# A change to a kernel

A Trainium2 kernel in Tile for eight cores. Each change is traced through the code before it is run; then its result is given, and at the end why.

## The inputs

From the reference program:

~~~python
kernel_name = 'mk_adj_seq_d1_adj_r2_a7f8b7'
~~~

The reference program's inputs, by name, type and shape, before any split over the cores:

~~~text
x: bfloat16 [8, 1024, 256]
adj: bfloat16 [8, 1024, 1024]
L0_gnn_Wq: bfloat16 [256, 256]
L0_gnn_bq: bfloat16 [256]
L0_gnn_Wk: bfloat16 [256, 256]
L0_gnn_bk: bfloat16 [256]
L0_gnn_Wv: bfloat16 [256, 256]
L0_gnn_bv: bfloat16 [256]
L0_gnn_Wo: bfloat16 [256, 256]
L0_gnn_bo: bfloat16 [256]
L0_gnn_gamma: bfloat16 [256]
L0_gnn_beta: bfloat16 [256]
~~~

## The kernel

This version passes the check below.

~~~python
import math
import concourse.bass as bass
from concourse import mybir
from concourse.libnrt import PhysicalAddress, get_dma_mask_from_physical
from concourse.masks import make_identity
BF = mybir.dt.bfloat16
F32 = mybir.dt.float32
AF = mybir.ActivationFunctionType
OP = mybir.AluOpType
N, D, H, DK = 1024, 256, 8, 32
NT = N // 128
NCH = 4
QT_PER = NT // NCH
SCALE = 1.0 / math.sqrt(DK)
def input_shard_spec():
    b = ("core_a", "core_b", "hbm")
    return {"x": (b, None, None), "adj": (b, None, None)}
def kernel(tc, ins, outs):
    nc = tc.nc
    x, adj, out = ins["x"][:, :, :], ins["adj"][:, :, :], outs[0][:, :, :]
    W = {k: ins["L0_gnn_W" + k][:, :] for k in "qkvo"}
    B = {k: ins["L0_gnn_b" + k][:] for k in "qkvo"}
    with (
        tc.tile_pool(name="const", bufs=1) as cp,
        tc.tile_pool(name="work", bufs=3) as wp,
        tc.tile_pool(name="small", bufs=4) as sp,
        tc.tile_pool(name="ps_s", bufs=2, space=bass.MemoryType.PSUM) as ps_s,
        tc.tile_pool(name="ps_o", bufs=2, space=bass.MemoryType.PSUM) as ps_o,
        tc.tile_pool(name="ps_m", bufs=2, space=bass.MemoryType.PSUM) as ps_m,
    ):
        xs = cp.tile([128, NT, D], BF, name="xs")
        xr = x[0].rearrange("(p t) d -> p t d", t=NT)
        nc.sync.dma_start(xs[:, 0:4, :], xr[:, 0:4, :])
        nc.scalar.dma_start(xs[:, 4:8, :], xr[:, 4:8, :])
        wn = {}
        for k, eng in zip("qkvo", (nc.sync, nc.scalar, nc.sync, nc.scalar)):
            wn[k] = cp.tile([128, 2, D], BF, name=f"wn_{k}")
            eng.dma_start(wn[k][:], W[k].rearrange("(a p) d -> p a d", p=128))
        bqk = cp.tile([128, 2, 2], BF, name="bqk")
        nc.gpsimd.dma_start(bqk[:, 0, :], B["q"].rearrange("(g p) -> p g", p=128))
        nc.gpsimd.dma_start(bqk[:, 1, :], B["k"].rearrange("(g p) -> p g", p=128))
        brow = cp.tile([1, 2, D], BF, name="brow")
        nc.gpsimd.dma_start(brow[:, 0, :], B["v"].unsqueeze(0))
        nc.gpsimd.dma_start(brow[:, 1, :], B["o"].unsqueeze(0))
        gb = cp.tile([128, 2, D], BF, name="gb")
        nc.gpsimd.dma_start(gb[:, 0, :], ins["L0_gnn_gamma"][:].unsqueeze(0).to_broadcast([128, D]))
        nc.gpsimd.dma_start(gb[:, 1, :], ins["L0_gnn_beta"][:].unsqueeze(0).to_broadcast([128, D]))
        ar = adj[0].rearrange("(p t) k -> p t k", t=NT)
        adjn = []
        for c in range(NCH):
            a = cp.tile([128, QT_PER, N], BF, name=f"adjn{c}")
            adjn.append(a)
            for t in range(QT_PER):
                (nc.sync if t == 0 else nc.scalar).dma_start(a[:, t, :], ar[:, c * QT_PER + t, :])
        ident = cp.tile([128, 128], BF, name="ident")
        make_identity(nc, ident[:])
        ones = cp.tile([1, 128], BF, name="ones")
        nc.vector.memset(ones[:], 1.0)
        mhalf = cp.tile([128, QT_PER], F32, name="mhalf")
        nc.vector.memset(mhalf[:], -0.5)
        v_sb = cp.tile([128, NT, H, DK + 1], BF, name="v_sb")
        nc.gpsimd.memset(v_sb[:], 1.0)
        wT = {}
        for k in "qkvo":
            wT[k] = cp.tile([128, 2, D], BF, name=f"wT_{k}")
        def weight_transpose(k):
            pt = ps_m.tile([128, 2, D], BF, name="m_ps", tag="m")
            for a in range(2):
                for b in range(2):
                    nc.tensor.transpose(
                        pt[:, a, b * 128 : (b + 1) * 128], wn[k][:, b, a * 128 : (a + 1) * 128], ident[:]
                    )
            nc.vector.tensor_copy(wT[k][:], pt[:])
        xT = cp.tile([128, 2, N], BF, name="xT")
        for half in range(2):
            pt = ps_m.tile([128, 2, 512], BF, name="m_ps", tag="m")
            for a in range(2):
                for i in range(4):
                    nc.tensor.transpose(
                        pt[:, a, i * 128 : (i + 1) * 128],
                        xs[:, half * 4 + i, a * 128 : (a + 1) * 128],
                        ident[:],
                    )
            nc.vector.tensor_copy(xT[:, :, half * 512 : (half + 1) * 512], pt[:])
        for k in "qk":
            weight_transpose(k)
        qkT = [cp.tile([128, 2, N], BF, name=f"qkT{i}") for i in range(2)]
        for g in range(2):
            for i, k in enumerate("qk"):
                pp = ps_s.tile([128, 2, 512], F32, name="s_ps", tag="s")
                for half in range(2):
                    for a in range(2):
                        nc.tensor.matmul(
                            pp[:, half, :],
                            wT[k][:, a, g * 128 : (g + 1) * 128],
                            xT[:, a, half * 512 : (half + 1) * 512],
                            start=(a == 0),
                            stop=(a == 1),
                        )
                dst = qkT[i][:, g, :].rearrange("p (h f) -> p h f", h=2)
                if i == 0:
                    nc.vector.tensor_scalar(dst, pp[:], bqk[:, i, g : g + 1], None, op0=OP.add)
                else:
                    nc.vector.tensor_scalar(dst, pp[:], bqk[:, i, g : g + 1], None, op0=OP.add)
        weight_transpose("v")
        for tp in range(4):
            pv = ps_o.tile([128, 2, D], F32, name="o_ps", tag="o")
            for j in range(2):
                t = tp * 2 + j
                for a in range(2):
                    nc.tensor.matmul(
                        pv[:, j, :], xT[:, a, t * 128 : (t + 1) * 128], wT["v"][:, a, :], start=(a == 0), stop=False
                    )
                nc.tensor.matmul(pv[:, j, :], ones[:], brow[:, 0, :], start=False, stop=True)
            nc.scalar.copy(
                v_sb[:, tp * 2 : tp * 2 + 2, :, 0:DK], pv[:].rearrange("p t (h d) -> p t h d", h=H)
            )
        weight_transpose("o")
        adjT = [cp.tile([128, NT, QT_PER, 128], BF, name=f"adjT{c}") for c in range(NCH)]
        def adj_part(c, hf):
            pt = ps_m.tile([128, 4, QT_PER, 128], BF, name="m_ps", tag="m")
            src = adjn[c][:].rearrange("p t (k j) -> p t j k", j=NT)
            for j in range(4):
                for t in range(QT_PER):
                    nc.tensor.transpose(pt[:, j, t, :], src[:, t, hf * 4 + j, :], ident[:])
            nc.vector.tensor_scalar(adjT[c][:, hf * 4 : hf * 4 + 4, :, :], pt[:], 1e-8, None, op0=OP.max)
        onat = [cp.tile([128, QT_PER, D], BF, name=f"onat{c}") for c in range(NCH)]
        ysb = [cp.tile([128, QT_PER, D], BF, name=f"ysb{c}") for c in range(NCH)]
        recv = [cp.tile([128, 8, QT_PER * D], BF, name=f"recv{c}") for c in range(NCH)]
        outv = out.rearrange("r (p t) d -> p r t d", t=NT)
        def tail(c):
            oT = sp.tile([128, 2, QT_PER, 128], BF, name="oT")
            pt = ps_m.tile([128, 2, QT_PER, 128], BF, name="m_ps", tag="m")
            for t in range(QT_PER):
                for a in range(2):
                    nc.tensor.transpose(pt[:, a, t, :], onat[c][:, t, a * 128 : (a + 1) * 128], ident[:])
            nc.vector.tensor_copy(oT[:], pt[:])
            py = ps_m.tile([128, QT_PER, D], F32, name="m_ps", tag="m")
            for t in range(QT_PER):
                nc.tensor.matmul(py[:, t, :], ident[:], xs[:, c * QT_PER + t, :], start=True, stop=False)
                nc.tensor.matmul(py[:, t, :], ones[:], brow[:, 1, :], start=False, stop=False)
                for a in range(2):
                    nc.tensor.matmul(py[:, t, :], oT[:, a, t, :], wT["o"][:, a, :], start=False, stop=(a == 1))
            st = sp.tile([128, QT_PER, 6], F32, name="st")
            mv = sp.tile([128, QT_PER, 2], F32, name="mv")
            rs = sp.tile([128, QT_PER], F32, name="rs")
            for t in range(QT_PER):
                nc.vector.bn_stats(st[:, t, :], py[:, t, :])
                nc.vector.bn_aggr(mv[:, t, :], st[:, t, :])
            nc.gpsimd.tensor_scalar(rs[:], mv[:, :, 1], 1e-5, None, op0=OP.add)
            nc.gpsimd.tensor_tensor(rs[:], rs[:], mhalf[:], op=OP.pow)
            z = sp.tile([128, QT_PER, D], BF, name="z")
            for t in range(QT_PER):
                nc.vector.tensor_scalar(
                    z[:, t, :], py[:, t, :], mv[:, t, 0:1], rs[:, t : t + 1], op0=OP.subtract, op1=OP.mult
                )
            nc.vector.tensor_tensor(z[:], z[:], gb[:, 0:1, :].to_broadcast([128, QT_PER, D]), op=OP.mult)
            nc.vector.tensor_tensor(ysb[c][:], z[:], gb[:, 1:2, :].to_broadcast([128, QT_PER, D]), op=OP.add)
        with tc.collective(
            replica_groups=[list(range(8))], shared_outs=[r[:] for r in recv], sems=NCH
        ) as cc:
            def exchange(c):
                for arm in tc.SwitchCoreId([mybir.EngineType.Pool, mybir.EngineType.SP], n=128):
                    me = arm.logical % 8
                    zero = next(
                        PhysicalAddress.from_phys(k)
                        for k in range(int(arm) // 8 * 8, int(arm) // 8 * 8 + 8)
                        if LOGICAL[k] % 8 == 0
                    )
                    if me:
                        cc.remote_dma(
                            recv[c][:, me, :],
                            ysb[c][:].rearrange("p t d -> p (t d)"),
                            remote_sem=cc.sems[c],
                            pid=zero.pnc,
                            routing_id=zero.rid,
                            dma_engine_mask=get_dma_mask_from_physical(arm.pa.phys, zero.phys),
                        )
                    else:
                        base = int(arm) // 8 * 8
                        total = sum(
                            bin(get_dma_mask_from_physical(k, zero.phys)).count("1")
                            for k in range(base, base + 8)
                            if k != zero.phys
                        )
                        if c == 0:
                            cc.wait_entry_barrier(synchronizes=[recv[0][:]])
                        cc.wait_inc(cc.sems[c], total, acquire=[recv[c][:]])
                        nc.sync.dma_start(
                            outv[:, 0, c * QT_PER : (c + 1) * QT_PER, :], ysb[c][:]
                        )
                        nc.sync.dma_start(
                            outv[:, 1:8, c * QT_PER : (c + 1) * QT_PER, :],
                            recv[c][:, 1:8, :].rearrange("p r (t d) -> p r t d", t=QT_PER),
                        )
            units = [(c, g, pr, kp) for c in range(NCH) for g in range(2) for pr in range(2) for kp in range(4)]
            sps, pms, ops = {}, {}, {}
            def score(i):
                c, g, pr, kp = units[i]
                s = ps_s.tile([128, 2, 2, 256], F32, name="s_ps", tag="s")
                for k2 in range(2):
                    for h in range(2):
                        r = (pr * 2 + h) * DK
                        kt = kp * 2 + k2
                        nc.tensor.matmul(
                            s[:, h, k2, :],
                            qkT[1][r : r + DK, g, kt * 128 : (kt + 1) * 128],
                            qkT[0][r : r + DK, g, c * 256 : (c + 1) * 256],
                            start=True,
                            stop=True,
                        )
                sps[i] = s
            def soft(i):
                c, g, pr, kp = units[i]
                pe = wp.tile([128, 2, 512], BF, name="pe")
                nc.scalar.activation(pe[:], sps.pop(i)[:].rearrange("p h k q -> p h (k q)"), AF.Exp, scale=SCALE)
                pm = wp.tile([128, 2, 2, QT_PER, 128], BF, name="pm")
                nc.vector.tensor_tensor(
                    pm[:].rearrange("p h k t q -> p h (k t q)"),
                    pe[:],
                    adjT[c][:, kp * 2 : kp * 2 + 2, :, :]
                    .rearrange("p k t q -> p (k t q)")
                    .unsqueeze(1)
                    .to_broadcast([128, 2, 512]),
                    op=OP.mult,
                )
                pms[i] = pm
            def pv(i):
                c, g, pr, kp = units[i]
                if pr == 0 and kp == 0:
                    ops[c, g] = ps_o.tile([128, QT_PER, 4, DK + 1], F32, name="o_ps", tag="o")
                o, pm = ops[c, g], pms.pop(i)
                for k2 in range(2):
                    for h in range(2):
                        for t in range(QT_PER):
                            first = pr == 0 and kp == 0 and k2 == 0 and h == 0 and t == 0
                            last = pr == 1 and kp == 3 and k2 == 1 and h == 1 and t == QT_PER - 1
                            nc.tensor.matmul(
                                o[:, t, pr * 2 + h, :],
                                pm[:, h, k2, t, :],
                                v_sb[:, kp * 2 + k2, g * 4 + pr * 2 + h, :],
                                start=first,
                                stop=last,
                                skip_group_check=True,
                            )
                if pr == 1 and kp == 3:
                    rc = sp.tile([128, QT_PER, 4, 1], F32, name="rc")
                    nc.vector.reciprocal(rc[:], o[:, :, :, DK : DK + 1])
                    nc.vector.tensor_tensor(
                        onat[c][:, :, g * 128 : (g + 1) * 128].rearrange("p t (h d) -> p t h d", h=4),
                        o[:, :, :, 0:DK],
                        rc[:].to_broadcast([128, QT_PER, 4, DK]),
                        op=OP.mult,
                    )
            adj_part(0, 0)
            adj_part(0, 1)
            score(0)
            score(1)
            n = len(units)
            for i in range(n):
                c, r = divmod(i, 16)
                soft(i)
                if i + 2 < n:
                    score(i + 2)
                if i >= 1:
                    pv(i - 1)
                if c + 1 < NCH and r in (8, 12):
                    adj_part(c + 1, (r - 8) // 4)
                if c and r == 3:
                    tail(c - 1)
                if c and r == 7:
                    exchange(c - 1)
            pv(n - 1)
            tail(NCH - 1)
            exchange(NCH - 1)
def _logical():
    from concourse.libnrt import ArmIdentity
    return [ArmIdentity(k, n=128).logical for k in range(128)]
LOGICAL = _logical()
~~~

## The check

Each version is built for the chip and then run in the instruction-level simulator with its race detector on. The run must end, and the outputs must be finite and agree with the reference within bounds. A version can fail by a data race, a semaphore race, a deadlock, NaN or inf, wrong values, a read of memory that it has not written, or a refusal by the build. The simulator fills memory that was never written with NaN and refuses most reads of bytes that still belong to an earlier tile. Tile gives a tile its slot at its first write; tiles of one tag take their slots in the order in which the code first writes them, while other ready work may be reordered; a deadlock over slots is found when the kernel is built. The race detector takes semaphore waits and drains, with what follows from them, as order. Queue order serves between TensorE's matmuls and transposes, except in the row-tile case below; on another engine it does not order a compute instruction's write after an earlier compute instruction's read, whatever the distance. It also counts as data races, when nothing orders them, two engines on one PSUM bank and 32-partition quadrant, reads included; two matmuls from different row tiles of one tiling mode into one bank and quadrant; and two Pool instructions in which different Q7 cores both read or both write the same 16 partitions, the cores being counted from each operand's start partition. A wait on an engine's compute instruction covers its earlier compute instructions. Most reads of SBUF or PSUM bytes last written under another tensor's name are refused, padding included.

## Change 1, to the kernel above

~~~diff
--- before.py
+++ after.py
@@ -1,7 +1,7 @@
 import math
 import concourse.bass as bass
 from concourse import mybir
-from concourse.libnrt import PhysicalAddress, get_dma_mask_from_physical
+from concourse.libnrt import ArmIdentity, PhysicalAddress, get_dma_mask_from_physical
 from concourse.masks import make_identity
 BF = mybir.dt.bfloat16
 F32 = mybir.dt.float32
@@ -9,9 +9,9 @@
 OP = mybir.AluOpType
 N, D, H, DK = 1024, 256, 8, 32
 NT = N // 128
-NCH = 4
-QT_PER = NT // NCH
+CH = [(0, 2), (2, 2), (4, 2), (6, 1), (7, 1)]
 SCALE = 1.0 / math.sqrt(DK)
+LOGICAL = [ArmIdentity(k, n=128).logical for k in range(128)]
 def input_shard_spec():
     b = ("core_a", "core_b", "hbm")
     return {"x": (b, None, None), "adj": (b, None, None)}
@@ -22,151 +22,183 @@
     B = {k: ins["L0_gnn_b" + k][:] for k in "qkvo"}
     with (
         tc.tile_pool(name="const", bufs=1) as cp,
-        tc.tile_pool(name="work", bufs=3) as wp,
-        tc.tile_pool(name="small", bufs=4) as sp,
-        tc.tile_pool(name="ps_s", bufs=2, space=bass.MemoryType.PSUM) as ps_s,
-        tc.tile_pool(name="ps_o", bufs=2, space=bass.MemoryType.PSUM) as ps_o,
-        tc.tile_pool(name="ps_m", bufs=2, space=bass.MemoryType.PSUM) as ps_m,
+        tc.tile_pool(name="work", bufs=4) as wp,
+        tc.tile_pool(name="small", bufs=3) as sp,
+        tc.tile_pool(name="ps_s", bufs=3, space=bass.MemoryType.PSUM) as ps_s,
+        tc.tile_pool(name="ps_o", bufs=1, space=bass.MemoryType.PSUM) as ps_o,
+        tc.tile_pool(name="ps_m", bufs=1, space=bass.MemoryType.PSUM) as ps_m,
     ):
-        xs = cp.tile([128, NT, D], BF, name="xs")
+        ident = cp.tile([128, 128], BF, name="ident")
+        make_identity(nc, ident[:])
         xr = x[0].rearrange("(p t) d -> p t d", t=NT)
-        nc.sync.dma_start(xs[:, 0:4, :], xr[:, 0:4, :])
-        nc.scalar.dma_start(xs[:, 4:8, :], xr[:, 4:8, :])
-        wn = {}
-        for k, eng in zip("qkvo", (nc.sync, nc.scalar, nc.sync, nc.scalar)):
-            wn[k] = cp.tile([128, 2, D], BF, name=f"wn_{k}")
+        ar = adj[0].rearrange("(p t) k -> p t k", t=NT)
+        xs = [cp.tile([128, 2, D], BF, name=f"xs{i}") for i in range(4)]
+        wn = {k: cp.tile([128, 2, D], BF, name=f"wn_{k}") for k in "qkvo"}
+        adjn = [cp.tile([128, nt, N], BF, name=f"adjn{c}") for c, (_, nt) in enumerate(CH)]
+        b8 = cp.tile([6, 128], BF, name="b8")
+        bo = cp.tile([1, D], BF, name="bo")
+        gb = cp.tile([128, 2, D], BF, name="gb")
+        def load_x(eng, i):
+            eng.dma_start(xs[i][:], xr[:, 2 * i : 2 * i + 2, :])
+        def load_w(eng, k):
             eng.dma_start(wn[k][:], W[k].rearrange("(a p) d -> p a d", p=128))
-        bqk = cp.tile([128, 2, 2], BF, name="bqk")
-        nc.gpsimd.dma_start(bqk[:, 0, :], B["q"].rearrange("(g p) -> p g", p=128))
-        nc.gpsimd.dma_start(bqk[:, 1, :], B["k"].rearrange("(g p) -> p g", p=128))
-        brow = cp.tile([1, 2, D], BF, name="brow")
-        nc.gpsimd.dma_start(brow[:, 0, :], B["v"].unsqueeze(0))
-        nc.gpsimd.dma_start(brow[:, 1, :], B["o"].unsqueeze(0))
-        gb = cp.tile([128, 2, D], BF, name="gb")
+        def load_adj(eng, c):
+            t0, nt = CH[c]
+            eng.dma_start(adjn[c][:], ar[:, t0 : t0 + nt, :])
+        load_x(nc.sync, 0)
+        load_w(nc.scalar, "k")
+        load_w(nc.sync, "q")
+        nc.scalar.dma_start(b8[0:2, :], B["q"].rearrange("(g p) -> g p", p=128))
+        nc.scalar.dma_start(b8[2:4, :], B["k"].rearrange("(g p) -> g p", p=128))
+        load_x(nc.sync, 1)
+        load_adj(nc.sync, 0)
+        load_w(nc.scalar, "v")
+        load_x(nc.sync, 2)
+        load_x(nc.sync, 3)
+        load_adj(nc.sync, 1)
+        nc.gpsimd.dma_start(b8[4:6, :], B["v"].rearrange("(g p) -> g p", p=128))
+        load_w(nc.sync, "o")
+        nc.gpsimd.dma_start(bo[:], B["o"].unsqueeze(0))
         nc.gpsimd.dma_start(gb[:, 0, :], ins["L0_gnn_gamma"][:].unsqueeze(0).to_broadcast([128, D]))
         nc.gpsimd.dma_start(gb[:, 1, :], ins["L0_gnn_beta"][:].unsqueeze(0).to_broadcast([128, D]))
-        ar = adj[0].rearrange("(p t) k -> p t k", t=NT)
-        adjn = []
-        for c in range(NCH):
-            a = cp.tile([128, QT_PER, N], BF, name=f"adjn{c}")
-            adjn.append(a)
-            for t in range(QT_PER):
-                (nc.sync if t == 0 else nc.scalar).dma_start(a[:, t, :], ar[:, c * QT_PER + t, :])
-        ident = cp.tile([128, 128], BF, name="ident")
-        make_identity(nc, ident[:])
-        ones = cp.tile([1, 128], BF, name="ones")
-        nc.vector.memset(ones[:], 1.0)
-        mhalf = cp.tile([128, QT_PER], F32, name="mhalf")
+        for c in range(2, len(CH)):
+            load_adj(nc.sync, c)
+        one = cp.tile([128, 128], BF, name="one")
+        nc.vector.memset(one[:], 1.0)
+        mone = cp.tile([128, 256], F32, name="mone")
+        nc.vector.memset(mone[:], -1.0)
+        mhalf = cp.tile([128, 2], F32, name="mhalf")
         nc.vector.memset(mhalf[:], -0.5)
-        v_sb = cp.tile([128, NT, H, DK + 1], BF, name="v_sb")
-        nc.gpsimd.memset(v_sb[:], 1.0)
-        wT = {}
-        for k in "qkvo":
-            wT[k] = cp.tile([128, 2, D], BF, name=f"wT_{k}")
-        def weight_transpose(k):
-            pt = ps_m.tile([128, 2, D], BF, name="m_ps", tag="m")
+        warm = sp.tile([128, 1], F32, name="warm")
+        nc.scalar.activation(warm[:], mhalf[:, 0:1], AF.Exp)
+        wT = {k: cp.tile([128, 2, D], BF, name=f"wT_{k}") for k in "qkvo"}
+        xT = [cp.tile([128, 2, 256], BF, name=f"xT{i}") for i in range(4)]
+        qT = [cp.tile([128, 2, nt * 128], BF, name=f"qT{c}") for c, (_, nt) in enumerate(CH)]
+        kT = [cp.tile([128, 2, 256], BF, name=f"kT{i}") for i in range(4)]
+        v_sb = [cp.tile([128, 2, D], BF, name=f"v{i}") for i in range(4)]
+        adjT = [cp.tile([128, NT, nt, 128], BF, name=f"adjT{c}") for c, (_, nt) in enumerate(CH)]
+        bT = cp.tile([128, 6], F32, name="bT")
+        bvT = cp.tile([128, 2], BF, name="bvT")
+        brow = cp.tile([1, D], BF, name="brow")
+        def ps(pool, shape, dt):
+            return (
+                ps_s.tile(shape, dt, name="s_ps", tag="s") if pool == "s" else ps_m.tile(shape, dt, name="m_ps", tag="m")
+            )
+        def evict(eng, dst, src, bias=None):
+            if eng is nc.scalar:
+                if bias is None:
+                    nc.scalar.copy(dst, src)
+                else:
+                    nc.scalar.activation(dst, src, AF.Identity, bias=bias)
+            elif bias is None:
+                nc.vector.tensor_copy(dst, src)
+            else:
+                nc.vector.tensor_scalar(dst, src, bias, None, op0=OP.add)
+        def w_part(k, gs, pool, eng):
+            pt = ps(pool, [128, 2, D], BF)
             for a in range(2):
-                for b in range(2):
+                for g in gs:
                     nc.tensor.transpose(
-                        pt[:, a, b * 128 : (b + 1) * 128], wn[k][:, b, a * 128 : (a + 1) * 128], ident[:]
-                    )
-            nc.vector.tensor_copy(wT[k][:], pt[:])
-        xT = cp.tile([128, 2, N], BF, name="xT")
-        for half in range(2):
-            pt = ps_m.tile([128, 2, 512], BF, name="m_ps", tag="m")
+                        pt[:, a, g * 128 : (g + 1) * 128], wn[k][:, g, a * 128 : (a + 1) * 128], ident[:]
+                    )
+            sl = slice(gs[0] * 128, (gs[-1] + 1) * 128)
+            evict(eng, wT[k][:, :, sl], pt[:, :, sl])
+        def x_part(i, pool, eng):
+            pt = ps(pool, [128, 2, 256], BF)
             for a in range(2):
-                for i in range(4):
+                for j in range(2):
                     nc.tensor.transpose(
-                        pt[:, a, i * 128 : (i + 1) * 128],
-                        xs[:, half * 4 + i, a * 128 : (a + 1) * 128],
-                        ident[:],
-                    )
-            nc.vector.tensor_copy(xT[:, :, half * 512 : (half + 1) * 512], pt[:])
-        for k in "qk":
-            weight_transpose(k)
-        qkT = [cp.tile([128, 2, N], BF, name=f"qkT{i}") for i in range(2)]
-        for g in range(2):
-            for i, k in enumerate("qk"):
-                pp = ps_s.tile([128, 2, 512], F32, name="s_ps", tag="s")
-                for half in range(2):
-                    for a in range(2):
-                        nc.tensor.matmul(
-                            pp[:, half, :],
-                            wT[k][:, a, g * 128 : (g + 1) * 128],
-                            xT[:, a, half * 512 : (half + 1) * 512],
-                            start=(a == 0),
-                            stop=(a == 1),
-                        )
-                dst = qkT[i][:, g, :].rearrange("p (h f) -> p h f", h=2)
-                if i == 0:
-                    nc.vector.tensor_scalar(dst, pp[:], bqk[:, i, g : g + 1], None, op0=OP.add)
-                else:
-                    nc.vector.tensor_scalar(dst, pp[:], bqk[:, i, g : g + 1], None, op0=OP.add)
-        weight_transpose("v")
-        for tp in range(4):
-            pv = ps_o.tile([128, 2, D], F32, name="o_ps", tag="o")
+                        pt[:, a, j * 128 : (j + 1) * 128], xs[i][:, j, a * 128 : (a + 1) * 128], ident[:]
+                    )
+            evict(eng, xT[i][:], pt[:])
+        def bias_part(pool):
+            pt = ps(pool, [128, 6], BF)
+            nc.tensor.transpose(pt[:, 0:4], b8[0:4, :], ident[0:4, 0:4])
+            nc.vector.tensor_copy(bT[:, 0:4], pt[:, 0:4])
+        def proj(dst, k, g, i, sl, pool, eng):
+            n = sl.stop - sl.start
+            pp = ps(pool, [128, n], F32)
+            for a in range(2):
+                nc.tensor.matmul(
+                    pp[:], wT[k][:, a, g * 128 : (g + 1) * 128], xT[i][:, a, sl], start=(a == 0), stop=(a == 1)
+                )
+            col = (0 if k == "q" else 2) + g
+            evict(eng, dst, pp[:], bias=bT[:, col : col + 1])
+        def k_part(i, g, pool, eng):
+            proj(kT[i][:, g, :], "k", g, i, slice(0, 256), pool, eng)
+        def q_part(c, g, pool, eng):
+            t0, nt = CH[c]
+            o = (t0 % 2) * 128
+            proj(qT[c][:, g, :], "q", g, t0 // 2, slice(o, o + nt * 128), pool, eng)
+        def v_part(i, pool, eng):
+            pv_ = ps(pool, [128, 2, D], F32)
             for j in range(2):
-                t = tp * 2 + j
                 for a in range(2):
                     nc.tensor.matmul(
-                        pv[:, j, :], xT[:, a, t * 128 : (t + 1) * 128], wT["v"][:, a, :], start=(a == 0), stop=False
-                    )
-                nc.tensor.matmul(pv[:, j, :], ones[:], brow[:, 0, :], start=False, stop=True)
-            nc.scalar.copy(
-                v_sb[:, tp * 2 : tp * 2 + 2, :, 0:DK], pv[:].rearrange("p t (h d) -> p t h d", h=H)
-            )
-        weight_transpose("o")
-        adjT = [cp.tile([128, NT, QT_PER, 128], BF, name=f"adjT{c}") for c in range(NCH)]
-        def adj_part(c, hf):
-            pt = ps_m.tile([128, 4, QT_PER, 128], BF, name="m_ps", tag="m")
+                        pv_[:, j, :], xT[i][:, a, j * 128 : (j + 1) * 128], wT["v"][:, a, :],
+                        start=(a == 0), stop=(a == 1),
+                    )
+            evict(eng, v_sb[i][:], pv_[:])
+        def brow_part(pool):
+            pt = ps(pool, [128, 6], BF)
+            nc.tensor.transpose(pt[:, 0:6], b8[:], ident[0:6, 0:6])
+            nc.vector.tensor_copy(bvT[:], pt[:, 4:6])
+            pb = ps(pool, [1, D], F32)
+            for a in range(2):
+                nc.tensor.matmul(pb[:], bvT[:, a : a + 1], wT["o"][:, a, :], start=(a == 0), stop=False)
+            nc.tensor.matmul(pb[:], one[0:1, 0:1], bo[:], start=False, stop=True)
+            nc.vector.tensor_copy(brow[:], pb[:])
+        def adj_part(c, hf, pool):
+            nt = CH[c][1]
+            nj = 8 // nt
+            pt = ps(pool, [128, nj, nt, 128], BF)
             src = adjn[c][:].rearrange("p t (k j) -> p t j k", j=NT)
-            for j in range(4):
-                for t in range(QT_PER):
-                    nc.tensor.transpose(pt[:, j, t, :], src[:, t, hf * 4 + j, :], ident[:])
-            nc.vector.tensor_scalar(adjT[c][:, hf * 4 : hf * 4 + 4, :, :], pt[:], 1e-8, None, op0=OP.max)
-        onat = [cp.tile([128, QT_PER, D], BF, name=f"onat{c}") for c in range(NCH)]
-        ysb = [cp.tile([128, QT_PER, D], BF, name=f"ysb{c}") for c in range(NCH)]
-        recv = [cp.tile([128, 8, QT_PER * D], BF, name=f"recv{c}") for c in range(NCH)]
+            for j in range(nj):
+                for t in range(nt):
+                    nc.tensor.transpose(pt[:, j, t, :], src[:, t, hf * nj + j, :], ident[:])
+            nc.vector.tensor_scalar(adjT[c][:, hf * nj : hf * nj + nj, :, :], pt[:], 1e-8, None, op0=OP.max)
+        oT = [cp.tile([128, 2, nt * 128], BF, name=f"oT{c}") for c, (_, nt) in enumerate(CH)]
+        ysb = [cp.tile([128, nt, D], BF, name=f"ysb{c}") for c, (_, nt) in enumerate(CH)]
+        recv = [cp.tile([128, 8, nt * D], BF, name=f"recv{c}") for c, (_, nt) in enumerate(CH)]
         outv = out.rearrange("r (p t) d -> p r t d", t=NT)
         def tail(c):
-            oT = sp.tile([128, 2, QT_PER, 128], BF, name="oT")
-            pt = ps_m.tile([128, 2, QT_PER, 128], BF, name="m_ps", tag="m")
-            for t in range(QT_PER):
-                for a in range(2):
-                    nc.tensor.transpose(pt[:, a, t, :], onat[c][:, t, a * 128 : (a + 1) * 128], ident[:])
-            nc.vector.tensor_copy(oT[:], pt[:])
-            py = ps_m.tile([128, QT_PER, D], F32, name="m_ps", tag="m")
-            for t in range(QT_PER):
-                nc.tensor.matmul(py[:, t, :], ident[:], xs[:, c * QT_PER + t, :], start=True, stop=False)
-                nc.tensor.matmul(py[:, t, :], ones[:], brow[:, 1, :], start=False, stop=False)
-                for a in range(2):
-                    nc.tensor.matmul(py[:, t, :], oT[:, a, t, :], wT["o"][:, a, :], start=False, stop=(a == 1))
-            st = sp.tile([128, QT_PER, 6], F32, name="st")
-            mv = sp.tile([128, QT_PER, 2], F32, name="mv")
-            rs = sp.tile([128, QT_PER], F32, name="rs")
-            for t in range(QT_PER):
+            t0, nt = CH[c]
+            last = c == len(CH) - 1
+            py = ps("m", [128, nt, D], F32)
+            for t in range(nt):
+                tt = t0 + t
+                nc.tensor.matmul(py[:, t, :], ident[:], xs[tt // 2][:, tt % 2, :], start=True, stop=False)
+                nc.tensor.matmul(py[:, t, :], one[0:1, :], brow[:], start=False, stop=False)
+                for g in range(2):
+                    nc.tensor.matmul(
+                        py[:, t, :], oT[c][:, g, t * 128 : (t + 1) * 128], wT["o"][:, g, :],
+                        start=False, stop=(g == 1),
+                    )
+            st = sp.tile([128, nt, 6], F32, name="st")
+            mv = sp.tile([128, nt, 2], F32, name="mv")
+            rs = sp.tile([128, nt], F32, name="rs")
+            for t in range(nt):
                 nc.vector.bn_stats(st[:, t, :], py[:, t, :])
                 nc.vector.bn_aggr(mv[:, t, :], st[:, t, :])
-            nc.gpsimd.tensor_scalar(rs[:], mv[:, :, 1], 1e-5, None, op0=OP.add)
-            nc.gpsimd.tensor_tensor(rs[:], rs[:], mhalf[:], op=OP.pow)
-            z = sp.tile([128, QT_PER, D], BF, name="z")
-            for t in range(QT_PER):
+            nc.vector.tensor_scalar(rs[:], mv[:, :, 1], 1e-5, None, op0=OP.add)
+            nc.gpsimd.tensor_tensor(rs[:], rs[:], mhalf[:, 0:nt], op=OP.pow)
+            z = sp.tile([128, nt, D], BF, name="z")
+            for t in range(nt):
                 nc.vector.tensor_scalar(
                     z[:, t, :], py[:, t, :], mv[:, t, 0:1], rs[:, t : t + 1], op0=OP.subtract, op1=OP.mult
                 )
-            nc.vector.tensor_tensor(z[:], z[:], gb[:, 0:1, :].to_broadcast([128, QT_PER, D]), op=OP.mult)
-            nc.vector.tensor_tensor(ysb[c][:], z[:], gb[:, 1:2, :].to_broadcast([128, QT_PER, D]), op=OP.add)
+            eng = nc.vector if last else nc.gpsimd
+            eng.tensor_tensor(z[:], z[:], gb[:, 0:1, :].to_broadcast([128, nt, D]), op=OP.mult)
+            eng.tensor_tensor(ysb[c][:], z[:], gb[:, 1:2, :].to_broadcast([128, nt, D]), op=OP.add)
         with tc.collective(
-            replica_groups=[list(range(8))], shared_outs=[r[:] for r in recv], sems=NCH
+            replica_groups=[list(range(8))], shared_outs=[r[:] for r in recv], sems=len(CH)
         ) as cc:
             def exchange(c):
+                t0, nt = CH[c]
                 for arm in tc.SwitchCoreId([mybir.EngineType.Pool, mybir.EngineType.SP], n=128):
                     me = arm.logical % 8
-                    zero = next(
-                        PhysicalAddress.from_phys(k)
-                        for k in range(int(arm) // 8 * 8, int(arm) // 8 * 8 + 8)
-                        if LOGICAL[k] % 8 == 0
-                    )
+                    base = int(arm) // 8 * 8
+                    zero = next(PhysicalAddress.from_phys(k) for k in range(base, base + 8) if LOGICAL[k] % 8 == 0)
                     if me:
                         cc.remote_dma(
                             recv[c][:, me, :],
@@ -177,7 +209,6 @@
                             dma_engine_mask=get_dma_mask_from_physical(arm.pa.phys, zero.phys),
                         )
                     else:
-                        base = int(arm) // 8 * 8
                         total = sum(
                             bin(get_dma_mask_from_physical(k, zero.phys)).count("1")
                             for k in range(base, base + 8)
@@ -186,94 +217,137 @@
                         if c == 0:
                             cc.wait_entry_barrier(synchronizes=[recv[0][:]])
                         cc.wait_inc(cc.sems[c], total, acquire=[recv[c][:]])
+                        nc.sync.dma_start(outv[:, 0, t0 : t0 + nt, :], ysb[c][:])
                         nc.sync.dma_start(
-                            outv[:, 0, c * QT_PER : (c + 1) * QT_PER, :], ysb[c][:]
+                            outv[:, 1:8, t0 : t0 + nt, :],
+                            recv[c][:, 1:8, :].rearrange("p r (t d) -> p r t d", t=nt),
                         )
-                        nc.sync.dma_start(
-                            outv[:, 1:8, c * QT_PER : (c + 1) * QT_PER, :],
-                            recv[c][:, 1:8, :].rearrange("p r (t d) -> p r t d", t=QT_PER),
-                        )
-            units = [(c, g, pr, kp) for c in range(NCH) for g in range(2) for pr in range(2) for kp in range(4)]
+            bats = []
+            for c, (t0, nt) in enumerate(CH):
+                for g in range(2):
+                    nb = 2 * nt
+                    bats += [(c, g, i, nb) for i in range(nb)]
             sps, pms, ops = {}, {}, {}
-            def score(i):
-                c, g, pr, kp = units[i]
-                s = ps_s.tile([128, 2, 2, 256], F32, name="s_ps", tag="s")
-                for k2 in range(2):
-                    for h in range(2):
-                        r = (pr * 2 + h) * DK
-                        kt = kp * 2 + k2
+            def score(b):
+                c, g, i, nb = bats[b]
+                nt = CH[c][1]
+                nk = NT // nb
+                s = [ps_s.tile([128, 2, nk, nt * 128], F32, name="s_ps", tag="s") for _ in range(2)]
+                for k2 in range(nk):
+                    kt = i * nk + k2
+                    for h in range(4):
+                        r = h * DK
                         nc.tensor.matmul(
-                            s[:, h, k2, :],
-                            qkT[1][r : r + DK, g, kt * 128 : (kt + 1) * 128],
-                            qkT[0][r : r + DK, g, c * 256 : (c + 1) * 256],
+                            s[h // 2][:, h % 2, k2, :],
+                            kT[kt // 2][r : r + DK, g, (kt % 2) * 128 : (kt % 2) * 128 + 128],
+                            qT[c][r : r + DK, g, :],
                             start=True,
                             stop=True,
                         )
-                sps[i] = s
-            def soft(i):
-                c, g, pr, kp = units[i]
-                pe = wp.tile([128, 2, 512], BF, name="pe")
-                nc.scalar.activation(pe[:], sps.pop(i)[:].rearrange("p h k q -> p h (k q)"), AF.Exp, scale=SCALE)
-                pm = wp.tile([128, 2, 2, QT_PER, 128], BF, name="pm")
-                nc.vector.tensor_tensor(
-                    pm[:].rearrange("p h k t q -> p h (k t q)"),
-                    pe[:],
-                    adjT[c][:, kp * 2 : kp * 2 + 2, :, :]
-                    .rearrange("p k t q -> p (k t q)")
-                    .unsqueeze(1)
-                    .to_broadcast([128, 2, 512]),
-                    op=OP.mult,
-                )
-                pms[i] = pm
-            def pv(i):
-                c, g, pr, kp = units[i]
-                if pr == 0 and kp == 0:
-                    ops[c, g] = ps_o.tile([128, QT_PER, 4, DK + 1], F32, name="o_ps", tag="o")
-                o, pm = ops[c, g], pms.pop(i)
-                for k2 in range(2):
-                    for h in range(2):
-                        for t in range(QT_PER):
-                            first = pr == 0 and kp == 0 and k2 == 0 and h == 0 and t == 0
-                            last = pr == 1 and kp == 3 and k2 == 1 and h == 1 and t == QT_PER - 1
+                sps[b] = s
+            def soft(b):
+                c, g, i, nb = bats[b]
+                nt = CH[c][1]
+                nk = NT // nb
+                pe = wp.tile([128, 4, 512], BF, name="pe")
+                s = sps.pop(b)
+                for pr in range(2):
+                    nc.scalar.activation(
+                        pe[:, 2 * pr : 2 * pr + 2, :], s[pr][:].rearrange("p h k q -> p h (k q)"), AF.Exp, scale=SCALE
+                    )
+                pm = wp.tile([128, 4, nk, nt * 128], BF, name="pm")
+                hs = [slice(0, 4)] if 0 < b < len(bats) - 1 else [slice(0, 2), slice(2, 4)]
+                for sl in hs:
+                    nc.vector.tensor_tensor(
+                        pm[:, sl].rearrange("p h k q -> p h (k q)"),
+                        pe[:, sl, :],
+                        adjT[c][:, i * nk : (i + 1) * nk, :, :]
+                        .rearrange("p k t q -> p (k t q)")
+                        .unsqueeze(1)
+                        .to_broadcast([128, sl.stop - sl.start, 512]),
+                        op=OP.mult,
+                    )
+                pms[b] = pm
+            def pv(b):
+                c, g, i, nb = bats[b]
+                nt = CH[c][1]
+                nk = NT // nb
+                q = nt * 128
+                if i == 0:
+                    ops[c, g] = ps_o.tile([128, 2, q], F32, name="o_ps", tag="o")
+                o, pm = ops[c, g], pms.pop(b)
+                for k2 in range(nk):
+                    kt = i * nk + k2
+                    for kind in range(2):
+                        for h in range(4):
+                            vs = v_sb[kt // 2][:, kt % 2, (g * 4 + h) * DK : (g * 4 + h + 1) * DK]
                             nc.tensor.matmul(
-                                o[:, t, pr * 2 + h, :],
-                                pm[:, h, k2, t, :],
-                                v_sb[:, kp * 2 + k2, g * 4 + pr * 2 + h, :],
-                                start=first,
-                                stop=last,
+                                o[h * DK : (h + 1) * DK, kind, :],
+                                one[:, 0:DK] if kind else vs,
+                                pm[:, h, k2, :],
+                                start=(i == 0 and k2 == 0 and kind == 0),
+                                stop=(i == nb - 1 and k2 == nk - 1 and kind == 1),
                                 skip_group_check=True,
                             )
-                if pr == 1 and kp == 3:
-                    rc = sp.tile([128, QT_PER, 4, 1], F32, name="rc")
-                    nc.vector.reciprocal(rc[:], o[:, :, :, DK : DK + 1])
-                    nc.vector.tensor_tensor(
-                        onat[c][:, :, g * 128 : (g + 1) * 128].rearrange("p t (h d) -> p t h d", h=4),
-                        o[:, :, :, 0:DK],
-                        rc[:].to_broadcast([128, QT_PER, 4, DK]),
-                        op=OP.mult,
-                    )
-            adj_part(0, 0)
-            adj_part(0, 1)
+                if i == nb - 1:
+                    last = c == len(CH) - 1
+                    os_ = sp.tile([128, 2, q], F32, name="os")
+                    nc.vector.tensor_copy(os_[:], o[:])
+                    rc = sp.tile([128, q], F32, name="rc")
+                    nc.gpsimd.tensor_tensor(rc[:], os_[:, 1, :], mone[:, 0:q], op=OP.pow)
+                    (nc.vector if last else nc.gpsimd).tensor_tensor(oT[c][:, g, :], os_[:, 0, :], rc[:], op=OP.mult)
+            S_, V_ = nc.scalar, nc.vector
+            bias_part("m")
+            w_part("k", [0], "s", V_)
+            x_part(0, "s", S_)
+            w_part("q", [0], "s", V_)
+            k_part(0, 0, "s", V_)
+            q_part(0, 0, "s", S_)
             score(0)
+            x_part(1, "m", S_)
+            k_part(1, 0, "m", V_)
             score(1)
-            n = len(units)
-            for i in range(n):
-                c, r = divmod(i, 16)
-                soft(i)
-                if i + 2 < n:
-                    score(i + 2)
-                if i >= 1:
-                    pv(i - 1)
-                if c + 1 < NCH and r in (8, 12):
-                    adj_part(c + 1, (r - 8) // 4)
-                if c and r == 3:
-                    tail(c - 1)
-                if c and r == 7:
-                    exchange(c - 1)
+            adj_part(0, 0, "m")
+            w_part("v", [0, 1], "m", V_)
+            v_part(0, "m", V_)
+            soft(0)
+            todo = {
+                0: [lambda: x_part(2, "m", V_), lambda: k_part(2, 0, "m", V_), lambda: v_part(1, "m", V_)],
+                1: [lambda: x_part(3, "m", V_), lambda: k_part(3, 0, "m", V_), lambda: adj_part(0, 1, "m")],
+                2: [lambda: v_part(2, "m", V_), lambda: w_part("k", [1], "m", V_), lambda: w_part("q", [1], "m", V_),
+                    lambda: k_part(0, 1, "m", V_), lambda: q_part(0, 1, "m", V_)],
+                3: [lambda: v_part(3, "m", V_), lambda: k_part(1, 1, "m", V_)],
+                4: [lambda: k_part(2, 1, "m", V_), lambda: k_part(3, 1, "m", V_), lambda: q_part(1, 0, "m", V_)],
+                5: [lambda: adj_part(1, 0, "m"), lambda: w_part("o", [0, 1], "m", V_)],
+                6: [lambda: adj_part(1, 1, "m"), lambda: q_part(1, 1, "m", V_)],
+                7: [lambda: brow_part("m")],
+            }
+            def add(b, *fs):
+                todo.setdefault(b, []).extend(fs)
+            first = {c: min(b for b in range(len(bats)) if bats[b][0] == c) for c in range(len(CH))}
+            for c in range(2, len(CH)):
+                nb = bats[first[c]][3]
+                f = first[c]
+                add(f - 4, lambda c=c: q_part(c, 0, "m", V_))
+                add(f - 3, lambda c=c: adj_part(c, 0, "m"))
+                if CH[c][1] == 2:
+                    add(f - 2, lambda c=c: adj_part(c, 1, "m"))
+                add(f - 2, lambda c=c: q_part(c, 1, "m", V_))
+            for c in range(1, len(CH)):
+                add(first[c] + 2, lambda c=c: tail(c - 1))
+                add(first[c] + 3, lambda c=c: exchange(c - 1))
+            n = len(bats)
+            for b in range(n):
+                if b:
+                    soft(b)
+                if b == 0:
+                    pass
+                elif b + 1 < n:
+                    score(b + 1)
+                if b:
+                    pv(b - 1)
+                for f in todo.get(b, []):
+                    f()
             pv(n - 1)
-            tail(NCH - 1)
-            exchange(NCH - 1)
-def _logical():
-    from concourse.libnrt import ArmIdentity
-    return [ArmIdentity(k, n=128).logical for k in range(128)]
-LOGICAL = _logical()
+            tail(len(CH) - 1)
+            exchange(len(CH) - 1)
~~~

### Trace

**Step 1. Hunks in order.**
- Imports and constants: `CH = [(0,2),(2,2),(4,2),(6,1),(7,1)]` replaces four equal chunks; `LOGICAL` moves up.
- Pools: `ps_s` 3, `ps_o` 1, `ps_m` 1, `work` 4, `small` 3.
- Loads: `xs` split in four; biases go into `b8` [6,128] and `bo`; the q and k biases move to `nc.scalar`.
- Constants: `one`, `mone`, `mhalf`, and `warm`, which is never read.
- Parts: `w_part`, `x_part`, `bias_part`, `proj`, `v_part`, `brow_part`, `adj_part`, over tags "s" and "m".
- `tail`: no output transpose; the last multiplies go to Pool except for the last chunk.
- Exchange: five semaphores, `t0`/`nt` indices.
- `score`/`soft`/`pv`: four heads a batch, two "s" tiles a batch; `pv` gives a transposed result plus a row of sums.
- Schedule: `todo` dictionary and new main loop.

**Step 2. PSUM space.** An "s" tile is `[128, 2, nk, nt * 128]` F32. With nt=2, nb=4 and nk=2, that is 2·2·256·4 = 4096 bytes. With nt=1, nb=2 and nk=4, it is 2·4·128·4 = 4096. Three slots take 6 banks. `o` is at most 2·256·4 = 2048 bytes, 1 bank. The largest "m" tile is 2048 bytes (`adj_part`: nj·nt = 8, 8·128·2), 1 bank. The sum is 8 of 8.

**Step 3. Do row tiles share a bank in `score`?** Heads use rows 0, 32, 64 and 96 and write `s[h // 2][:, h % 2, k2, :]`. One h%2 plane is nk·nt·128·4 = 2048 bytes, exactly a bank, so four heads use four banks. A later k2 meets the same bank from the same row tile. A reused slot may turn from heads 0,1 to heads 2,3, but the exp that read it stands between, by the release.

**Step 4. Can the three "s" slots deadlock?** `score(0)` takes two, and `score(1)` takes the third with its A tile. Its B tile needs the slot of `score(0)` A, freed by `soft(0)`, which is written later in the code. That exp needs only `score(0)` and a fresh `pe` slot, so it is ready work and can be issued ahead of the blocked matmul. The parts between them use tag "m" and depend on nothing of `score(1)`. In the steady state `soft(b)` precedes `score(b + 1)`. No cycle forms.

**Step 5. The single "m" slot.** Each part writes, evicts and drops its tile before the next tile. `brow_part` takes two, but `bvT` is copied from `pt` before `pb` is first written. `ps_o` with one slot: the next group's first matmul waits for `tensor_copy(os_[:], o[:])`, which depends only on earlier matmuls and, from the fourth group on, on the readers of an earlier `os_`.

**Step 6. Written-bits in `pv`.** Output is `o[h * DK : (h + 1) * DK, kind, :]`, one quadrant per head. `start` holds at i=0, k2=0, kind=0 for every h. The PSUM page of the Trainium skill says such a flag clears the bank on the quadrants written, so the four heads do not disturb each other. For kind=1 the first matmul finds clear bits and overwrites; afterwards both kinds add. All four have K=128, so only column tiles differ, with disjoint partitions.

**Step 7. Values of `pv`.** lhsT `vs` is [128 keys, 32], rhs `pm[:, h, k2, :]` is [128 keys, q], so the result is features by queries. `one[:, 0:DK]` repeats the sum of weights on 32 partitions. `rc` is that sum to the power -1, on Pool from SBUF `os_`; Pool never touches PSUM here. `oT[c][:, g, :]` has feature h·32+d in group g, which matches `wT["o"][:, g, :]`.

**Step 8. The bias of v.** Weights add to one after normalisation, so adding bv at the end is equal. `brow_part` forms bv·Wo^T + bo with `bvT`, copied from `pt` columns 4 and 5. `bT` columns 4 and 5 stay unwritten; `col` runs over 0 to 3 only, and `bias_part` reads only `b8[0:4, :]` and `pt[:, 0:4]`, both written.

**Step 9. Is everything written before it is read?** `first` is 0, 8, 16, 24, 28, with 32 batches.
- Prelude: kT[0], qT[0], kT[1] for group 0 precede `score(0)` and `score(1)`.
- b=1: `score(2)` needs kT[2], in todo[0]. `pv(0)` needs v[0], done.
- b=2: `soft(2)` needs adjT planes 4 and 5, from `adj_part(0, 1)` in todo[1]; `score(3)` needs kT[3], todo[1]; `pv(1)` needs v[1], todo[0].
- b=3: `score(4)` needs group 1 of kT[0] and qT[0], todo[2], after the `w_part` calls there.
- b=4 to 6: kT[1..3] group 1 come from todo[3] and todo[4]. v[2] and v[3] come in todo[2] and todo[3], before `pv(2)` and `pv(3)`.
- b=7: `score(8)` needs qT[1], todo[4].
- Middle, c=2: q at 12, adj at 13 and 14, second q at 14; first score at 15, group 1 at 19.
- c=4: q at 24, adj at 25, q at 26; `score(28)` runs at 27, `score(30)` at 29. With nt=1, nj=8, so one `adj_part` fills all planes.
- `tail(0)` at 10 follows `brow_part` at 7 and `pv(7)` at 8. `tail(3)` at 30 follows `pv(27)` at 28.

**Step 10. Chunk slices.** Chunk 4: t0=7, `xT[3]`, o=128, slice 128:256. Chunk 3: o=0. `xs[tt // 2][:, tt % 2, :]` gives token plane 7 from `xs[3]`, plane 1. Output slices 0:2, 2:4, 4:6, 6:7, 7:8 cover eight planes.

**Step 11. Exchange.** Each chunk has its own semaphore and its own total from the masks. `ysb[c]` is now written by Pool for chunks 0 to 3, and a remote DMA reads it. Tile tracks that write and orders the DMA after it. Core 0's waits do not hold a sender.

**Step 12. Operand legality.** Did the move of q and k biases to `nc.scalar` introduce a cast? HWDGE cannot cast, by the DMA page of the Trainium skill. The inputs list gives the biases as bfloat16, and `b8` is a BF tile, so there is no cast. Transposes of K=4 and K=6 write even counts of bf16 at unit step. `evict` with `AF.Identity` takes a [128,1] fp32 bias. Pool operands all start at partition 0.

**Step 13. Forecast.** No certain fault was found. The riskiest new access is the sums plane of `o`, written without a start flag; `start=(i == 0 and k2 == 0 and kind == 0)` on each quadrant closes it. The remaining doubt is the tight "s" slots. A pass is expected.

Verdict before the run: it passes the check (chance of passing: 80 in 100).

### Result

The version passed the check.

## Why change 1 passed

A near version read memory that it had not written, or went out of bounds:

~~~text
concourse.bass_interp.WorkerFailure: Worker process crashed during simulation: 1 (exit code 1), 2 (exit code 1), 3 (exit code 1), 4 (exit code 1), 5 (exit code 1), 6 (exit code 1), 7 (exit code 1), 8 (exit code 1)
Worker 1 raised RuntimeError: Attempt to read data for sbuf tensor adjT0_181 (id: 48) accessed memory that's uninitialized
(The other workers' errors are in this exception's `raised`, and on stderr.)
~~~

From that version to this one:

~~~diff
--- before.py
+++ after.py
@@ -313,11 +313,12 @@
             soft(0)
             todo = {
-                0: [lambda: x_part(2, "m", V_), lambda: k_part(2, 0, "m", V_)],
-                1: [lambda: x_part(3, "m", V_), lambda: k_part(3, 0, "m", V_), lambda: v_part(1, "m", V_)],
-                2: [lambda: adj_part(0, 1, "m"), lambda: w_part("k", [1], "m", V_), lambda: w_part("q", [1], "m", V_)],
-                3: [lambda: v_part(2, "m", V_), lambda: k_part(0, 1, "m", V_), lambda: q_part(0, 1, "m", V_)],
-                4: [lambda: v_part(3, "m", V_), lambda: k_part(1, 1, "m", V_), lambda: k_part(2, 1, "m", V_)],
-                5: [lambda: k_part(3, 1, "m", V_), lambda: q_part(1, 0, "m", V_), lambda: adj_part(1, 0, "m")],
-                6: [lambda: w_part("o", [0, 1], "m", V_), lambda: adj_part(1, 1, "m"), lambda: q_part(1, 1, "m", V_)],
+                0: [lambda: x_part(2, "m", V_), lambda: k_part(2, 0, "m", V_), lambda: v_part(1, "m", V_)],
+                1: [lambda: x_part(3, "m", V_), lambda: k_part(3, 0, "m", V_), lambda: adj_part(0, 1, "m")],
+                2: [lambda: v_part(2, "m", V_), lambda: w_part("k", [1], "m", V_), lambda: w_part("q", [1], "m", V_),
+                    lambda: k_part(0, 1, "m", V_), lambda: q_part(0, 1, "m", V_)],
+                3: [lambda: v_part(3, "m", V_), lambda: k_part(1, 1, "m", V_)],
+                4: [lambda: k_part(2, 1, "m", V_), lambda: k_part(3, 1, "m", V_), lambda: q_part(1, 0, "m", V_)],
+                5: [lambda: adj_part(1, 0, "m"), lambda: w_part("o", [0, 1], "m", V_)],
+                6: [lambda: adj_part(1, 1, "m"), lambda: q_part(1, 1, "m", V_)],
                 7: [lambda: brow_part("m")],
             }
~~~

The easiest place to break is the program order of the hand-written `todo` table. The loop runs `soft(b)`, `score(b + 1)`, `pv(b - 1)` and only then `todo[b]`. A part must therefore stand in an entry below the trip whose call consumes it, because a read traced before its writer has nothing to wait for.

`soft(2)` has i=2 and nk=2, so it reads `adjT[0]` planes 4 and 5. `adj_part(0, 0, "m")` fills only planes 0 to 3; `adj_part(0, 1, "m")` fills 4 to 7. In this version that call is in `todo[1]`, one trip earlier. In the near version it was in `todo[2]`, after `soft(2)`, and the message names uninitialized bytes of `adjT0_181`. The message does not name the instruction, but the `tensor_tensor` in `soft` is the only reader of `adjT` in the code, and `soft(2)` is the only batch that runs before its planes are written.

The same rewrite cures five later late writers of the near version. `v_part(2)` and `v_part(3)` came after `pv(2)` and `pv(3)`. The group-1 parts `k_part(0, 1)` with `q_part(0, 1)`, and `k_part(1, 1)`, came after `score(4)` and `score(5)`. Each now sits one entry earlier. How those five alone would fail was not run. The rule comes from the code's loop order and the checker's stated refusal of unwritten reads.

On a chip. No chip run of this version is shown, and a pass in the simulator leaves that open.

The trace in hindsight. The forecast was right. Step 9 decided it: it placed `adj_part(0, 1)` in todo[1] before `soft(2)`, and v[2], v[3] and the group-1 kT and qT before their readers, which are the near version's late writers. Its numbers recount: 32 batches, chunk starts 0, 8, 16, 24, 28, and 8 PSUM banks. It did not list `adjT[1]`, whose parts in todo[5] and todo[6] precede `soft(8)` and `soft(10)`.

Step 12 read the bias dtype from the inputs list; the build's acceptance of the `nc.scalar` loads agrees with it. The pass also settles the doubt over the three "s" slots in step 4: Tile found no slot deadlock.

To carry over. When preparation work is spread over the trips of a software-pipelined loop by a table, compare each entry with the first trip that reads its bytes, using the position inside the trip at which the table runs.
